# A change to a kernel

A Trainium2 kernel in Tile for eight cores. Each change is traced through the code before it is run; then its result is given, and at the end why.

## The inputs

From the reference program:

~~~python
kernel_name = 'mk_adaln_d1_jaxref_r8_6d157e'
~~~

The reference program's inputs, by name, type and shape, before any split over the cores:

~~~text
L0_attn_x: bfloat16 [2, 1024, 128]
L0_attn_Wk: bfloat16 [128, 128]
L0_attn_Wq: bfloat16 [128, 128]
L0_attn_Wv: bfloat16 [128, 128]
L0_attn_Wo: bfloat16 [128, 128]
L0_attn_bo: bfloat16 [128]
L0_attn_kln_w: bfloat16 [8]
L0_attn_kln_b: bfloat16 [8]
L0_attn_qln_w: bfloat16 [8]
L0_attn_qln_b: bfloat16 [8]
L0_ffn_router_w: bfloat16 [128, 8]
L0_ffn_w1: bfloat16 [8, 128, 512]
L0_ffn_b1: bfloat16 [8, 512]
L0_ffn_w2: bfloat16 [8, 512, 128]
L0_ffn_b2: bfloat16 [8, 128]
L0_c: bfloat16 [2, 128]
L0_wmod: bfloat16 [128, 768]
~~~

## The kernel

This version passes the check below.

~~~python
import numpy as np
import ml_dtypes
import concourse.bass as bass
import concourse.tile as tile
from concourse import mybir
from concourse.kernels.custom_comms.mesh import tile_mesh_allgather_device
F32 = mybir.dt.float32
BF = mybir.dt.bfloat16
U32 = mybir.dt.uint32
ACT = mybir.ActivationFunctionType
OP = mybir.AluOpType
AX = mybir.AxisListType
ENG = mybir.EngineType
GROUPS = [list(range(8))]
P = 128
EPS = 1e-5
ACT_EXPERTS = (1, 3, 5)
def input_shard_spec():
    return {
        "L0_attn_x": ("core_a", None, None),
        "L0_c": ("core_a", None),
    }
def _const_table():
    p = np.arange(P)
    ident = np.eye(P)
    cen = ident - (p[:, None] // 8 == p[None, :] // 8) / 8.0
    blk8 = (p[:, None] // 8 == p[None, :] // 8) / 8.0
    strict = (p[:, None] < p[None, :]) * 1.0
    hm = (p[:, None] // 8 == np.arange(16)[None, :]) * 1.0
    io = np.broadcast_to(np.arange(8.0)[None, :], (P, 8))
    sel = np.array([[0.0 if q % 8 in ACT_EXPERTS else 1.0] for q in p])
    return np.concatenate([ident, cen, blk8, strict, hm, io, sel, sel], 1).astype(ml_dtypes.bfloat16)
def _core_table():
    out = np.zeros((8, P, 56))
    k = np.arange(P)
    m = np.arange(32)
    for pid in range(8):
        b, j = pid // 4, pid % 4
        out[pid, :, :32] = np.where(k[:, None] <= 4 * m[None, :] + j, 3.0e38, 0.0)
        for r in range(8):
            rb, rj = r // 4, r % 4
            out[pid, :, 32 + r] = rb == b
            out[pid, :, 40 + r] = rb == b and rj <= j
            out[pid, :, 48 + r] = rb < b
    return out.astype(ml_dtypes.bfloat16)
def kernel(tc: tile.TileContext, ins: dict, outs: list) -> None:
    nc = tc.nc
    x = ins["L0_attn_x"]
    out = outs[0]
    pid = nc.partition_id()
    j = pid % 4
    ctab = nc.inline_tensor(_const_table(), name="ctab")
    ptab = nc.inline_tensor(_core_table(), name="ptab")
    with (
        tc.tile_pool(name="cst", bufs=1) as cst,
        tc.tile_pool(name="wk", bufs=2) as wk,
        tc.tile_pool(name="pp", bufs=4) as pp,
        tc.tile_pool(name="sc", bufs=2, space=bass.MemoryType.PSUM) as scp,
        tc.tile_pool(name="nd", bufs=1, space=bass.MemoryType.PSUM) as ndp,
        tc.tile_pool(name="yp", bufs=1, space=bass.MemoryType.PSUM) as ypp,
        tc.tile_pool(name="mm", bufs=2, space=bass.MemoryType.PSUM) as mmp,
    ):
        xa = cst.tile([P, 8, P], BF, name="xa")
        x3 = x[0].rearrange("(k p) d -> p k d", p=P)
        cT = cst.tile([P, 1], BF, name="cT")
        ct = cst.tile([P, 4 * P + 26], BF, name="ct")
        wmod = cst.tile([P, 6 * P], BF, name="wmod")
        wkq = cst.tile([P, 2, P], BF, name="wkq")
        wv = cst.tile([P, P], BF, name="wv")
        nc.sync.dma_start(xa[:, 0:2, :], x3[:, 0:2, :])
        nc.scalar.dma_start(xa[:, 2:4, :], x3[:, 2:4, :])
        nc.scalar.dma_start(cT[:], ins["L0_c"][:, :].rearrange("a d -> d a"))
        nc.sync.dma_start(ct[:], ctab[:, :])
        nc.sync.dma_start(wmod[:, 0 : 2 * P], ins["L0_wmod"][:, 0 : 2 * P])
        nc.sync.dma_start(wkq[:, 0, :], ins["L0_attn_Wk"][:, :])
        nc.sync.dma_start(wkq[:, 1, :], ins["L0_attn_Wq"][:, :])
        nc.sync.dma_start(xa[:, 4:8, :], x3[:, 4:8, :])
        nc.sync.dma_start(wv[:], ins["L0_attn_Wv"][:, :])
        nc.sync.dma_start(wmod[:, 2 * P : 6 * P], ins["L0_wmod"][:, 2 * P : 6 * P])
        ident = ct[:, 0:P]
        cen = ct[:, P : 2 * P]
        blk8 = ct[:, 2 * P : 3 * P]
        strict = ct[:, 3 * P : 4 * P]
        hmask = ct[:, 4 * P : 4 * P + 16]
        eidx = ct[:, 4 * P + 16 : 4 * P + 24]
        esel = ct[0:8, 4 * P + 24 : 4 * P + 25]
        lnw = cst.tile([P, 4], BF, name="lnw")
        for i, n in enumerate(["L0_attn_kln_w", "L0_attn_qln_w", "L0_attn_qln_b"]):
            src = ins[n][:]
            nc.gpsimd.dma_start(
                lnw[:, i : i + 1],
                bass.AP(tensor=src.tensor, offset=src.offset, ap=[[0, 16], [1, 8], [1, 1]]),
            )
        pt = cst.tile([P, 56], BF, name="pt")
        nc.sync.dma_start(pt[:], ptab[bass.ds(pid, 1), :, :].rearrange("a p f -> (a p) f"))
        cmask = pt[:, 0:32]
        wo = cst.tile([P, P], BF, name="wo")
        nc.sync.dma_start(wo[:], ins["L0_attn_Wo"][:, :])
        bo = cst.tile([P, P], BF, name="bo")
        nc.sync.dma_start(bo[:], ins["L0_attn_bo"][:].partition_broadcast(P))
        xq = cst.tile([P, 2, P], BF, name="xq")
        nc.sync.dma_start(
            xq[:].unsqueeze(2),
            x[0].rearrange("(q p j) d -> p q j d", q=2, j=4)[:, :, bass.ds(j, 1), :],
        )
        rw = cst.tile([P, 8], BF, name="rw")
        nc.sync.dma_start(rw[:], ins["L0_ffn_router_w"][:, :])
        b1n = cst.tile([8, 512], BF, name="b1n")
        nc.sync.dma_start(b1n[:], ins["L0_ffn_b1"][:, :])
        b2t = cst.tile([8, P], BF, name="b2t")
        nc.sync.dma_start(b2t[:], ins["L0_ffn_b2"][:, :])
        w1 = cst.tile([P, 8, 512], BF, name="w1")
        w2 = cst.tile([P, 8, 4, P], BF, name="w2")
        for e in range(0, 8, 2):
            nc.sync.dma_start(w1[:, e : e + 2, :], ins["L0_ffn_w1"][e : e + 2].rearrange("e d f -> d e f"))
            nc.sync.dma_start(
                w2[:, e : e + 2], ins["L0_ffn_w2"][e : e + 2].rearrange("e (p t) d -> p e t d", t=4)
            )
        w1v = w1[:].rearrange("p e (f t) -> p e t f", t=4)
        order = tc.manual_schedule(engines={ENG.PE, ENG.Activation, ENG.DVE})
        order.__enter__()
        nc.scalar.preload_act_table_set("natural_log_exp_and_others")
        wz = cst.tile([P, 512], BF, name="wz")
        nc.vector.memset(wz[:], 0.0)
        def warm(k, n=512):
            wp = ypp.tile([P, 512], F32, tag="yp", name="wp")
            for _ in range(k):
                nc.tensor.matmul(wp[:, 0:n], wz[:, 0:P], wz[:, 0:n], start=True, stop=True)
        epsc = cst.tile([P, 1], F32, name="epsc")
        nc.vector.memset(epsc[:], EPS)
        c01 = cst.tile([P, 2, 2], F32, name="c01")
        nc.vector.memset(c01[:, :, 0:1], 0.0)
        nc.vector.memset(c01[:, :, 1:2], 1.0)
        vx = cst.tile([P, 8, 16, 9], BF, name="vx")
        nc.vector.memset(vx[:, :, :, 8:9], 1.0)
        pbd = cst.tile([P, 3, 2, 8, P], BF, name="pbd")
        for i in range(3):
            nc.vector.memset(pbd[:, i, :, :, 0 : 32 * (i + 1)], 0.0)
        ones = cst.tile([P, P], BF, name="ones")
        nc.gpsimd.memset(ones[:], 1.0)
        hmx = cst.tile([P, 16, P], BF, name="hmx")
        for hh in range(2):
            nc.gpsimd.tensor_copy(
                hmx[:, 8 * hh : 8 * hh + 8], hmask[:, 8 * hh : 8 * hh + 8].unsqueeze(2).to_broadcast([P, 8, P])
            )
        qsc = cst.tile([P, 2], F32, name="qsc")
        kws = wk.tile([P, 1], F32, name="kws")
        nc.gpsimd.tensor_scalar(kws[:], lnw[:, 0:1], 8.0 ** -0.5, None, OP.mult)
        nc.gpsimd.tensor_tensor(qsc[:], lnw[:, 1:3], kws[:].to_broadcast([P, 2]), OP.mult)
        st = wk.tile([P, 8, 6], F32, name="st")
        mv = wk.tile([P, 8, 2], F32, name="mv")
        rs = wk.tile([P, 8], F32, name="rs")
        xn = cst.tile([P, 8, P], BF, name="xn")
        hT = cst.tile([P, 8, P], BF, name="hT")
        def ln_stats(hf):
            for kt in range(4 * hf, 4 * hf + 4):
                nc.vector.bn_stats(st[:, kt, :], xa[:, kt, :])
            for kt in range(4 * hf, 4 * hf + 4):
                nc.vector.bn_aggr(mv[:, kt, :], st[:, kt, :])
        def ln_rs(hf):
            ks = slice(4 * hf, 4 * hf + 4)
            nc.scalar.activation(rs[:, ks], mv[:, ks, 1], ACT.Ln, bias=epsc[:])
            nc.scalar.activation(rs[:, ks], rs[:, ks], ACT.Exp, scale=-0.5)
        def ln_xn(eng, kt):
            eng.tensor_scalar(
                xn[:, kt, :], xa[:, kt, :], mv[:, kt, 0:1], rs[:, kt : kt + 1], OP.subtract, OP.mult
            )
        def ln_tp(kt, tp):
            nc.tensor.transpose(tp[:, kt % 4, :], xn[:, kt, :], ident)
        def ln_h(k0, k1, tp):
            nc.vector.tensor_scalar(
                hT[:, k0:k1, :], tp[:, k0 % 4 : k0 % 4 + k1 - k0, :], mc[:, 1:2], mc[:, 0:1], OP.mult, OP.add
            )
        se = wk.tile([P, 1], F32, name="se")
        sil = cst.tile([P, 1], BF, name="sil")
        mc = cst.tile([P, 4], F32, name="mc")
        def modulation(g):
            modc = mmp.tile([P, 2], F32, tag="mm", name="modc")
            for n in range(2):
                i = 3 * g + n
                nc.tensor.matmul(modc[:, n : n + 1], wmod[:, i * P : (i + 1) * P], sil[:], start=True, stop=True)
            nc.vector.tensor_tensor(mc[:, 2 * g : 2 * g + 2], modc[:], c01[:, 0, :], OP.add)
        gg = cst.tile([P, 2, P], F32, name="gg")
        wog = cst.tile([P, P], BF, name="wog")
        xqg = cst.tile([P, 2, P], F32, name="xqg")
        silb = cst.tile([P, P], BF, name="silb")
        def gates(g):
            modr = mmp.tile([P, P], F32, tag="mm", name="modr")
            nc.tensor.matmul(modr[:], silb[:], wmod[:, (2 + 3 * g) * P : (3 + 3 * g) * P], start=True, stop=True)
            mr = wk.tile([P, P], F32, name="mr")
            nc.vector.tensor_copy(mr[:], modr[:])
            sg = wk.tile([P, P], F32, name="sg")
            ab = wk.tile([P, P], F32, name="ab")
            nc.gpsimd.tensor_scalar(sg[:], mr[:], 0.0, 2.0, OP.is_ge, OP.mult)
            nc.gpsimd.tensor_scalar(sg[:], sg[:], -1.0, None, OP.add)
            nc.gpsimd.tensor_tensor(ab[:], sg[:], mr[:], OP.mult)
            nc.gpsimd.tensor_scalar(ab[:], ab[:], 0.25, None, OP.max)
            nc.gpsimd.tensor_tensor(gg[:, g, :], sg[:], ab[:], OP.mult)
            if g == 0:
                nc.gpsimd.tensor_tensor(wog[:], wo[:], gg[:, 0, :], OP.mult)
                bog = wk.tile([P, P], F32, name="bog")
                nc.gpsimd.tensor_tensor(bog[:], bo[:], gg[:, 0, :], OP.mult)
                for qt in range(2):
                    nc.gpsimd.tensor_tensor(xqg[:, qt, :], xq[:, qt, :], bog[:], OP.add)
        wT = cst.tile([P, 2, P], BF, name="wT")
        wc = cst.tile([P, 2, P], BF, name="wc")
        kT = cst.tile([P, 8, P], BF, name="kT")
        qp = cst.tile([P, 2, P], BF, name="qp")
        qm = cst.tile([P, 2, 16, P], BF, name="qm")
        hTj = hT[:].rearrange("p k (m j) -> p k m j", j=4)
        class KProj:
            def __init__(self, k0, k1, pool, tag):
                self.k0, self.k1, self.n = k0, k1, (k1 - k0) * P
                self.pool, self.tag = pool, tag
            def mm(self):
                self.ps = self.pool.tile([P, 2, self.n], F32, tag=self.tag, name="kps")
                nc.tensor.matmul(
                    self.ps[:, 0, :],
                    wc[:, 0, :],
                    hT[:, self.k0 : self.k1, :].rearrange("p a b -> p (a b)"),
                    start=True,
                    stop=True,
                )
            def sq(self):
                self.sqt = wk.tile([P, self.n], BF, tag="sq", name="sq")
                nc.scalar.activation(self.sqt[:], self.ps[:, 0, :], ACT.Square)
            def var(self):
                nc.tensor.matmul(self.ps[:, 1, :], blk8, self.sqt[:], start=True, stop=True)
            def ln(self):
                self.rk = wk.tile([P, self.n], F32, tag="rk", name="rk")
                nc.scalar.activation(self.rk[:], self.ps[:, 1, :], ACT.Ln, bias=epsc[:])
            def exp(self):
                nc.scalar.activation(self.rk[:], self.rk[:], ACT.Exp, scale=-0.5)
            def mul(self):
                nc.vector.tensor_tensor(
                    kT[:, self.k0 : self.k1, :].rearrange("p a b -> p (a b)"), self.ps[:, 0, :], self.rk[:], OP.mult
                )
        class QProj(KProj):
            def __init__(self, qt):
                KProj.__init__(self, 0, 1, mmp, "mm")
                self.qt = qt
            def mm(self):
                self.ps = mmp.tile([P, 2, P], F32, tag="mm", name="qps")
                nc.tensor.matmul(
                    self.ps[:, 0, :].rearrange("p (a b c) -> p a b c", b=32, c=1),
                    wc[:, 1, :],
                    hTj[:, 4 * self.qt : 4 * self.qt + 4, :, bass.ds(j, 1)],
                    start=True,
                    stop=True,
                )
            def mul(self):
                qh = wk.tile([P, P], F32, name="qh")
                nc.vector.tensor_tensor(qh[:], self.ps[:, 0, :], self.rk[:], OP.mult)
                nc.vector.tensor_scalar(qp[:, self.qt, :], qh[:], qsc[:, 0:1], qsc[:, 1:2], OP.mult, OP.add)
        def mask_q(qt, h0, h1, eng=nc.vector):
            eng.tensor_tensor(
                qm[:, qt, h0:h1, :],
                qp[:, qt, :].unsqueeze(1).to_broadcast([P, h1 - h0, P]),
                hmx[:, h0:h1, :],
                OP.mult,
            )
        class VProj:
            def __init__(self, hf):
                self.hf = hf
            def mm(self):
                pool, tag = (scp, "sc") if self.hf == 0 else (mmp, "mm")
                self.ps = pool.tile([P, 4, P], F32, tag=tag, name="vps")
                for kt in range(4):
                    nc.tensor.matmul(self.ps[:, kt, :], hT[:, 4 * self.hf + kt, :], wv[:], start=True, stop=True)
            def ev(self, act):
                k = 4 * self.hf
                o = vx[:, k : k + 4, :, 0:8].rearrange("p k h i -> p (k h) i")
                i = self.ps[:].rearrange("p k (h i) -> p (k h) i", i=8)
                if act:
                    nc.scalar.activation(o, i, ACT.Copy)
                else:
                    nc.vector.tensor_copy(o, i)
        nd = ndp.tile([P, 2, 16, 9], F32, name="nd")
        units = [(qt, hh, kt) for qt in range(2) for hh in range(2) for kt in range(4 * qt + 4)]
        spt = {}
        ppt = {}
        def scores(u, c):
            qt, hh, kt = units[u]
            m0 = max(0, 32 * (kt - 4 * qt))
            if u == 0:
                spt[u, c] = (
                    mmp.tile([P, 4, P], F32, tag="mm", name="s0")
                    if c == 0
                    else ypp.tile([P, 4, P], F32, tag="yp", name="s0")
                )[:]
            elif c == 0:
                s = scp.tile([P, 8, P], F32, tag="sc", name="s")
                spt[u, 0], spt[u, 1] = s[:, 0:4], s[:, 4:8]
                spt[u] = s
            nc.tensor.matmul(
                spt[u, c][:, :, m0:P],
                kT[:, kt, :],
                qm[:, qt, 8 * hh + 4 * c : 8 * hh + 4 * c + 4, m0:P],
                start=True,
                stop=True,
            )
        def expo(u):
            qt, hh, kt = units[u]
            i = kt - 4 * qt
            m0 = max(0, 32 * i)
            if i <= 0:
                pb = pp.tile([P, 8, P], BF, tag="pb", name="pb")[:]
            else:
                pb = pbd[:, i - 1, hh]
            if u == 0:
                for c in range(2):
                    nc.scalar.activation(pb[:, 4 * c : 4 * c + 4, :], spt[u, c], ACT.Exp)
            else:
                nc.scalar.activation(pb[:, :, m0:P], spt.pop(u)[:, :, m0:P], ACT.Exp)
            ppt[u] = pb
        def causal(u):
            qt, hh, kt = units[u]
            i = kt - 4 * qt
            if i >= 0:
                pb = ppt[u]
                nc.vector.tensor_tensor(
                    pb[:, :, 32 * i : 32 * i + 32],
                    pb[:, :, 32 * i : 32 * i + 32],
                    cmask.unsqueeze(1).to_broadcast([P, 8, 32]),
                    OP.min,
                )
        def av(u):
            qt, hh, kt = units[u]
            pb = ppt.pop(u)
            for h in range(8):
                nc.tensor.matmul(
                    nd[:, qt, 8 * hh + h, :],
                    pb[:, h, :],
                    vx[:, kt, 8 * hh + h, :],
                    start=(hh, kt, h) == (0, 0, 0),
                    stop=(hh, kt, h) == (1, 4 * qt + 3, 7),
                    skip_group_check=True,
                )
        x1 = cst.tile([P, 2, P], F32, name="x1")
        h2T = cst.tile([P, 2, P], BF, name="h2T")
        em = cst.tile([P, 2, 8], BF, name="em")
        em32 = cst.tile([P, 2, 8], F32, name="em32")
        gk = cst.tile([P, 2], F32, name="gk")
        acc = cst.tile([P, 2, P], F32, name="acc")
        class Post:
            def __init__(self, qt):
                self.qt = qt
            def norm(self):
                rd = wk.tile([P, 16], F32, name="rd")
                nc.vector.reciprocal(rd[:], nd[:, self.qt, :, 8])
                self.o = wk.tile([P, 16, 8], BF, name="o")
                nc.vector.tensor_tensor(
                    self.o[:], nd[:, self.qt, :, 0:8], rd[:].unsqueeze(2).to_broadcast([P, 16, 8]), OP.mult
                )
            def tr(self):
                otp = mmp.tile([P, P], BF, tag="mm", name="otp")
                nc.tensor.transpose(otp[:], self.o[:].rearrange("p h i -> p (h i)"), ident)
                self.oT = wk.tile([P, P], BF, name="oT")
                nc.vector.tensor_copy(self.oT[:], otp[:])
            def wo(self):
                op = mmp.tile([P, P], F32, tag="mm", name="op")
                nc.tensor.matmul(op[:], self.oT[:], wog[:], start=True, stop=True)
                xr = x1[:, self.qt, :]
                nc.vector.tensor_tensor(xr, op[:], xqg[:, self.qt, :], OP.add)
                s2 = wk.tile([P, 6], F32, name="s2")
                self.m2 = wk.tile([P, 2], F32, name="m2")
                nc.vector.bn_stats(s2[:], xr)
                nc.vector.bn_aggr(self.m2[:], s2[:])
            def ln(self):
                self.r2 = wk.tile([P, 1], F32, name="r2")
                nc.scalar.activation(self.r2[:], self.m2[:, 1:2], ACT.Ln, bias=epsc[:])
                nc.scalar.activation(self.r2[:], self.r2[:], ACT.Exp, scale=-0.5)
            def hn(self):
                self.h = wk.tile([P, P], BF, name="hn")
                nc.vector.tensor_scalar(
                    self.h[:], x1[:, self.qt, :], self.m2[:, 0:1], self.r2[:], OP.subtract, OP.mult
                )
            def tr2(self):
                tp = mmp.tile([P, P], BF, tag="mm", name="tp2")
                nc.tensor.transpose(tp[:], self.h[:], ident)
                nc.vector.tensor_scalar(h2T[:, self.qt, :], tp[:], mc[:, 3:4], mc[:, 2:3], OP.mult, OP.add)
        class Route:
            def __init__(self, qt):
                self.qt = qt
            def mm(self):
                self.lg = mmp.tile([P, 8], F32, tag="mm", name="lg")
                nc.tensor.matmul(self.lg[:], h2T[:, self.qt, :], rw[:], start=True, stop=True)
            def pick(self):
                qt = self.qt
                self.ls = wk.tile([P, 8], F32, name="ls")
                nc.vector.tensor_copy(self.ls[:], self.lg[:])
                mx = wk.tile([P, 8], F32, name="mx")
                nc.vector.max(mx[:], self.ls[:])
                ix = wk.tile([P, 8], U32, name="ix")
                nc.vector.max_index(ix[:], mx[:], self.ls[:])
                self.nmx = wk.tile([P, 1], F32, name="nmx")
                nc.vector.tensor_scalar(self.nmx[:], mx[:, 0:1], -1.0, None, OP.mult)
                ixf = wk.tile([P, 1], F32, name="ixf")
                nc.vector.tensor_copy(ixf[:], ix[:, 0:1])
                nc.vector.tensor_scalar(em[:, qt, :], eidx, ixf[:], None, OP.is_equal)
                nc.gpsimd.tensor_copy(em32[:, qt, :], em[:, qt, :])
            def gate(self):
                ex = wk.tile([P, 8], F32, name="ex")
                sm = wk.tile([P, 1], F32, name="sm")
                nc.scalar.activation(ex[:], self.ls[:], ACT.Exp, bias=self.nmx[:], accum_out=sm[:])
                nc.vector.reciprocal(gk[:, self.qt : self.qt + 1], sm[:])
            def bias(self):
                etp = mmp.tile([8, P], BF, tag="mm", name="etp")
                nc.tensor.transpose(etp[:], em[:, self.qt, :], ident)
                self.eT = wk.tile([8, P], BF, name="eT")
                nc.vector.tensor_copy(self.eT[:], etp[:])
            def bias2(self):
                yb = mmp.tile([P, P], F32, tag="mm", name="yb")
                nc.tensor.matmul(yb[:], self.eT[:], cb[:, self.qt, :], start=True, stop=True)
                nc.scalar.activation(acc[:, self.qt, :], yb[:], ACT.Copy)
        b1t = cst.tile([P, 8, 4], BF, name="b1t")
        b1f = cst.tile([P, 8, 4], F32, name="b1f")
        nb1 = cst.tile([P, 8, 4], F32, name="nb1")
        cb = cst.tile([8, 2, P], BF, name="cb")
        es = cst.tile([8, 1], F32, name="es")
        idf = cst.tile([P, P], F32, name="idf")
        bsb = cst.tile([P, 8], F32, name="bsb")
        def bias_in():
            btp0 = mmp.tile([P, 4, 8], BF, tag="mm", name="btp0")
            for t in range(4):
                nc.tensor.transpose(btp0[:, t, :], b1n[:].rearrange("e (f t) -> e t f", t=4)[:, t, :], ident[0:8, 0:8])
            nc.vector.tensor_copy(b1t[:].rearrange("p e t -> p t e"), btp0[:])
            nc.gpsimd.tensor_scalar(nb1[:], b1t[:], -1.0, None, OP.mult)
            nc.gpsimd.tensor_copy(b1f[:], b1t[:])
            nc.gpsimd.tensor_copy(idf[:], ident)
            nc.gpsimd.tensor_copy(es[:], esel)
        def bias_mid():
            bps = mmp.tile([P, 8], F32, tag="mm", name="bps")
            for e in range(8):
                for f in range(4):
                    nc.tensor.matmul(bps[:, e : e + 1], w2[:, e, f, :], b1t[:, e, f : f + 1], start=f == 0, stop=f == 3)
            nc.vector.tensor_copy(bsb[:], bps[:])
        def bias_out():
            btp = mmp.tile([8, P], F32, tag="mm", name="btp")
            nc.tensor.transpose(btp[:], bsb[:], idf[:])
            nc.vector.tensor_tensor(cb[:, 0, :], btp[:], b2t[:], OP.add)
            nc.vector.scalar_tensor_tensor(cb[:, 1, :], btp[:], es[:], b2t[:], OP.mult, OP.add)
        hps = {}
        def moe_up(qt, e, act):
            hp = mmp.tile([P, 4, P], F32, tag="mm", name="hp")
            h1 = wk.tile([P, 4, P], BF, name="h1", bufs=4)
            for f in range(4):
                nc.tensor.matmul(hp[:, f, :], w1v[:, e, f, :], h2T[:, qt, :], start=True, stop=True)
            if act:
                for f in range(4):
                    nc.scalar.activation(h1[:, f, :], hp[:, f, :], ACT.Relu, bias=b1f[:, e, f : f + 1])
            else:
                nc.vector.tensor_tensor(
                    h1[:], hp[:], nb1[:, e, :].unsqueeze(2).to_broadcast([P, 4, P]), OP.max
                )
            hps[qt, e] = h1
        def moe_down(qt, e):
            h1 = hps.pop((qt, e))
            yp = ypp.tile([P, P], F32, tag="yp", name="yp")
            for f in range(4):
                nc.tensor.matmul(yp[:], h1[:, f, :], w2[:, e, f, :], start=f == 0, stop=f == 3)
            nc.vector.scalar_tensor_tensor(
                acc[:, qt, :], yp[:], em32[:, qt, e : e + 1], acc[:, qt, :], OP.mult, OP.add
            )
        q0, q1 = QProj(0), QProj(1)
        ka, kb = KProj(0, 2, mmp, "mm"), KProj(2, 4, scp, "sc")
        kc, kd = KProj(4, 6, mmp, "mm"), KProj(6, 8, mmp, "mm")
        v0, v1 = VProj(0), VProj(1)
        warm(8)
        nc.scalar.activation(se[:], cT[:], ACT.Exp, scale=-1.0)
        ln_stats(0)
        ln_rs(0)
        nc.vector.tensor_scalar(se[:], se[:], 1.0, None, OP.add)
        nc.vector.reciprocal(se[:], se[:])
        nc.vector.tensor_tensor(sil[:], se[:], cT[:], OP.mult)
        ln_xn(nc.vector, 0)
        modulation(0)
        wtp = scp.tile([P, 2, P], BF, tag="sc", name="wtp")
        for a in range(2):
            nc.tensor.transpose(wtp[:, a, :], wkq[:, a, :], ident)
        nc.scalar.activation(wT[:], wtp[:], ACT.Copy)
        tpa = mmp.tile([P, 4, P], BF, tag="mm", name="tpa")
        tpb = mmp.tile([P, 4, P], BF, tag="mm", name="tpb")
        warm(1)
        ln_tp(0, tpa)
        ln_xn(nc.vector, 1)
        ln_tp(1, tpa)
        ln_xn(nc.vector, 2)
        wcp = scp.tile([P, 2, P], F32, tag="sc", name="wcp")
        for a in range(2):
            nc.tensor.matmul(wcp[:, a, :], wT[:, a, :], cen, start=True, stop=True)
        nc.scalar.activation(wc[:], wcp[:], ACT.Copy)
        ln_tp(2, tpb)
        ln_h(0, 2, tpa)
        ln_xn(nc.vector, 3)
        warm(1)
        ln_tp(3, tpb)
        ln_h(2, 4, tpb)
        nc.vector.tensor_copy(silb[:], sil[:].to_broadcast([P, P]))
        warm(1)
        ka.mm()
        q0.mm()
        kb.mm()
        v0.mm()
        ka.sq()
        q0.sq()
        ka.var()
        q0.var()
        warm(5)
        ln_stats(1)
        v0.ev(False)
        ka.ln()
        q0.ln()
        ka.exp()
        q0.exp()
        kb.sq()
        kb.var()
        warm(2)
        ka.mul()
        q0.mul()
        mask_q(0, 0, 4)
        mask_q(0, 4, 8)
        mask_q(0, 8, 16, nc.gpsimd)
        ln_rs(1)
        kb.ln()
        kb.exp()
        scores(0, 0)
        scores(0, 1)
        kb.mul()
        scores(1, 0)
        scores(1, 1)
        for kt in range(4, 8):
            ln_xn(nc.vector, kt)
        tp1 = {}
        def hf1_tp():
            tp1[0] = mmp.tile([P, 4, P], BF, tag="mm", name="tp1")
            for kt in range(4, 8):
                ln_tp(kt, tp1[0])
        p0, p1, r0, r1 = Post(0), Post(1), Route(0), Route(1)
        todo = {
            0: [hf1_tp],
            1: [lambda: ln_h(4, 8, tp1[0]), q1.mm],
            2: [q1.sq, q1.var],
            3: [q1.ln],
            4: [q1.exp, q1.mul, lambda: mask_q(1, 0, 8), lambda: mask_q(1, 8, 16, nc.gpsimd), v1.mm, lambda: gates(0)],
            5: [lambda: v1.ev(False), lambda: modulation(1)],
            6: [kc.mm],
            7: [kc.sq, kc.var, kd.mm],
            8: [kc.ln, kd.sq, kd.var],
            9: [kc.exp, kc.mul, kd.ln, p0.norm],
            10: [kd.exp, kd.mul, p0.tr, bias_in],
            11: [p0.wo, bias_mid],
            12: [p0.ln, p0.hn, bias_out, lambda: gates(1)],
            13: [p0.tr2],
            14: [r0.mm, r0.pick],
            15: [r0.gate, r0.bias],
            16: [r0.bias2],
        }
        up_at = {14: 0, 15: 1, 16: 2, 17: 3, 18: 4, 19: 5, 20: 6, 22: 7}
        dn_at = {16: [0], 17: [1], 18: [2], 19: [3], 20: [4], 21: [5], 22: [6]}
        n = len(units)
        for u in range(n):
            if u >= 1 and u + 1 < n:
                scores(u + 1, 0)
                scores(u + 1, 1)
            expo(u)
            causal(u)
            if u >= 1:
                av(u - 1)
            for f in todo.get(u, []):
                f()
            if u in up_at:
                moe_up(0, up_at[u], False)
            for e in dn_at.get(u, []):
                moe_down(0, e)
        av(n - 1)
        p1.norm()
        p1.tr()
        moe_down(0, 7)
        p1.wo()
        p1.ln()
        p1.hn()
        p1.tr2()
        r1.mm()
        moe_up(1, 0, False)
        r1.pick()
        moe_up(1, 1, True)
        r1.gate()
        r1.bias()
        r1.bias2()
        for e in range(2, 10):
            if e < 8:
                moe_up(1, e, e in ACT_EXPERTS)
            moe_down(1, e - 2)
        order.__exit__(None, None, None)
        eall = cst.tile([P, 8, 16], BF, name="eall")
        tile_mesh_allgather_device(
            tc, eall[:], em[:].rearrange("p q e -> p (q e)"), "R p f -> S p R f", replica_groups=GROUPS
        )
        ew = wk.tile([P, 3, 16, 8], F32, name="ew")
        esb = wk.tile([P, 3, 16], BF, name="esb")
        for i in range(3):
            nc.gpsimd.tensor_tensor(
                ew[:, i],
                eall[:].rearrange("p r f -> p f r"),
                pt[:, 32 + 8 * i : 40 + 8 * i].unsqueeze(1).to_broadcast([P, 16, 8]),
                OP.mult,
            )
        for w in (4, 2, 1):
            nc.gpsimd.tensor_tensor(ew[:, :, :, 0:w], ew[:, :, :, 0:w], ew[:, :, :, w : 2 * w], OP.add)
        nc.gpsimd.tensor_copy(esb[:], ew[:, :, :, 0])
        pps = mmp.tile([P, 2, 8], F32, tag="mm", name="pps")
        ppf = pps[:].rearrange("p q e -> p (q e)")
        nc.tensor.matmul(ppf, strict, esb[:, 0, :], start=True, stop=False, skip_group_check=True)
        nc.tensor.matmul(ppf, ident, esb[:, 1, :], start=False, stop=False, skip_group_check=True)
        for qt in range(2):
            for q2 in range(2):
                nc.tensor.matmul(
                    pps[:, qt, :], ones[:], esb[:, 2, 8 * q2 : 8 * q2 + 8], start=False, stop=False, skip_group_check=True
                )
        nc.tensor.matmul(pps[:, 1, :], ones[:], esb[:, 0, 0:8], start=False, stop=True, skip_group_check=True)
        yq = cst.tile([P, 2, P], BF, name="yq")
        yall = cst.tile([P, 2, 8, P], BF, name="yall")
        ov = out.rearrange("b (q p j) d -> q p b j d", q=2, j=4)
        pj = wk.tile([P, 2, 8], F32, name="pj")
        pos = wk.tile([P, 2], F32, name="pos")
        g2 = wk.tile([P, 2], F32, name="g2")
        nc.vector.tensor_tensor(pj[:], pps[:], em32[:], OP.mult)
        nc.vector.tensor_reduce(pos[:], pj[:], AX.X, OP.add)
        nc.vector.tensor_scalar(pos[:], pos[:], 256.5, None, OP.is_le)
        nc.vector.tensor_tensor(g2[:], pos[:], gk[:], OP.mult)
        for qt in range(2):
            yt = wk.tile([P, P], F32, name="yt")
            nc.vector.scalar_tensor_tensor(yt[:], acc[:, qt, :], g2[:, qt : qt + 1], gg[:, 1, :], OP.mult, OP.mult)
            nc.vector.tensor_tensor(yq[:, qt, :], yt[:], x1[:, qt, :], OP.add)
            tile_mesh_allgather_device(tc, yall[:, qt], yq[:, qt, :], "R p f -> S p R f", replica_groups=GROUPS)
            for b in range(2):
                [nc.sync, nc.scalar][b].dma_start(ov[qt, :, b], yall[:, qt, 4 * b : 4 * b + 4, :])
~~~

## The check

Each version is built for the chip and then run in the instruction-level simulator with its race detector on. The run must end, and the outputs must be finite and agree with the reference within bounds. A version can fail by a data race, a semaphore race, a deadlock, NaN or inf, wrong values, a read of memory that it has not written, or a refusal by the build. The simulator fills memory that was never written with NaN and refuses most reads of bytes that still belong to an earlier tile. Tile gives a tile its slot at its first write; tiles of one tag take their slots in the order in which the code first writes them, while other ready work may be reordered; a deadlock over slots is found when the kernel is built.

## Change 1, to the kernel above

~~~diff
--- before.py
+++ after.py
@@ -14,7 +14,7 @@
 GROUPS = [list(range(8))]
 P = 128
 EPS = 1e-5
-ACT_EXPERTS = (1, 3, 5)
+ACT_EXPERTS = ((7,), (0, 2, 4))
 def input_shard_spec():
     return {
         "L0_attn_x": ("core_a", None, None),
@@ -28,8 +28,8 @@
     strict = (p[:, None] < p[None, :]) * 1.0
     hm = (p[:, None] // 8 == np.arange(16)[None, :]) * 1.0
     io = np.broadcast_to(np.arange(8.0)[None, :], (P, 8))
-    sel = np.array([[0.0 if q % 8 in ACT_EXPERTS else 1.0] for q in p])
-    return np.concatenate([ident, cen, blk8, strict, hm, io, sel, sel], 1).astype(ml_dtypes.bfloat16)
+    sel = np.array([[0.0 if q % 8 in s else 1.0 for s in ACT_EXPERTS] for q in p])
+    return np.concatenate([ident, cen, blk8, strict, hm, io, sel], 1).astype(ml_dtypes.bfloat16)
 def _core_table():
     out = np.zeros((8, P, 56))
     k = np.arange(P)
@@ -83,7 +83,7 @@
         strict = ct[:, 3 * P : 4 * P]
         hmask = ct[:, 4 * P : 4 * P + 16]
         eidx = ct[:, 4 * P + 16 : 4 * P + 24]
-        esel = ct[0:8, 4 * P + 24 : 4 * P + 25]
+        esel = ct[0:8, 4 * P + 24 : 4 * P + 26]
         lnw = cst.tile([P, 4], BF, name="lnw")
         for i, n in enumerate(["L0_attn_kln_w", "L0_attn_qln_w", "L0_attn_qln_b"]):
             src = ins[n][:]
@@ -184,11 +184,13 @@
         wog = cst.tile([P, P], BF, name="wog")
         xqg = cst.tile([P, 2, P], F32, name="xqg")
         silb = cst.tile([P, P], BF, name="silb")
+        grow = {}
+        def gates_mm(g):
+            grow[g] = mmp.tile([P, P], F32, tag="mm", name="modr")
+            nc.tensor.matmul(grow[g][:], silb[:], wmod[:, (2 + 3 * g) * P : (3 + 3 * g) * P], start=True, stop=True)
         def gates(g):
-            modr = mmp.tile([P, P], F32, tag="mm", name="modr")
-            nc.tensor.matmul(modr[:], silb[:], wmod[:, (2 + 3 * g) * P : (3 + 3 * g) * P], start=True, stop=True)
             mr = wk.tile([P, P], F32, name="mr")
-            nc.vector.tensor_copy(mr[:], modr[:])
+            nc.vector.tensor_copy(mr[:], grow[g][:])
             sg = wk.tile([P, P], F32, name="sg")
             ab = wk.tile([P, P], F32, name="ab")
             nc.gpsimd.tensor_scalar(sg[:], mr[:], 0.0, 2.0, OP.is_ge, OP.mult)
@@ -249,9 +251,10 @@
                     stop=True,
                 )
             def mul(self):
-                qh = wk.tile([P, P], F32, name="qh")
-                nc.vector.tensor_tensor(qh[:], self.ps[:, 0, :], self.rk[:], OP.mult)
-                nc.vector.tensor_scalar(qp[:, self.qt, :], qh[:], qsc[:, 0:1], qsc[:, 1:2], OP.mult, OP.add)
+                self.qh = wk.tile([P, P], F32, name="qh")
+                nc.vector.tensor_tensor(self.qh[:], self.ps[:, 0, :], self.rk[:], OP.mult)
+            def aff(self):
+                nc.vector.tensor_scalar(qp[:, self.qt, :], self.qh[:], qsc[:, 0:1], qsc[:, 1:2], OP.mult, OP.add)
         def mask_q(qt, h0, h1, eng=nc.vector):
             eng.tensor_tensor(
                 qm[:, qt, h0:h1, :],
@@ -263,7 +266,7 @@
             def __init__(self, hf):
                 self.hf = hf
             def mm(self):
-                pool, tag = (scp, "sc") if self.hf == 0 else (mmp, "mm")
+                pool, tag = (scp, "sc") if self.hf == 0 else (ypp, "yp")
                 self.ps = pool.tile([P, 4, P], F32, tag=tag, name="vps")
                 for kt in range(4):
                     nc.tensor.matmul(self.ps[:, kt, :], hT[:, 4 * self.hf + kt, :], wv[:], start=True, stop=True)
@@ -318,7 +321,8 @@
             i = kt - 4 * qt
             if i >= 0:
                 pb = ppt[u]
-                nc.vector.tensor_tensor(
+                eng = nc.gpsimd if 20 <= u < 23 else nc.vector
+                eng.tensor_tensor(
                     pb[:, :, 32 * i : 32 * i + 32],
                     pb[:, :, 32 * i : 32 * i + 32],
                     cmask.unsqueeze(1).to_broadcast([P, 8, 32]),
@@ -413,11 +417,23 @@
                 yb = mmp.tile([P, P], F32, tag="mm", name="yb")
                 nc.tensor.matmul(yb[:], self.eT[:], cb[:, self.qt, :], start=True, stop=True)
                 nc.scalar.activation(acc[:, self.qt, :], yb[:], ACT.Copy)
+        rk_in = cst.tile([P, 8, P], BF, name="rk_in")
+        rk_row = cst.tile([P, 8, P], BF, name="rk_row")
+        rk_all = cst.tile([P, 8, P], BF, name="rk_all")
+        def rank_weights():
+            def bc(k):
+                return pt[:, 32 + 8 * k : 40 + 8 * k].unsqueeze(2).to_broadcast([P, 8, P])
+            on, ii = (t.unsqueeze(1).to_broadcast([P, 8, P]) for t in (strict, ident))
+            nc.gpsimd.tensor_tensor(rk_in[:], on, bc(0), OP.mult)
+            nc.gpsimd.tensor_tensor(rk_all[:], ii, bc(1), OP.mult)
+            nc.gpsimd.tensor_tensor(rk_in[:], rk_in[:], rk_all[:], OP.add)
+            nc.gpsimd.tensor_copy(rk_row[:], bc(0))
+            nc.gpsimd.tensor_copy(rk_all[:], bc(2))
         b1t = cst.tile([P, 8, 4], BF, name="b1t")
         b1f = cst.tile([P, 8, 4], F32, name="b1f")
         nb1 = cst.tile([P, 8, 4], F32, name="nb1")
         cb = cst.tile([8, 2, P], BF, name="cb")
-        es = cst.tile([8, 1], F32, name="es")
+        es = cst.tile([8, 2], F32, name="es")
         idf = cst.tile([P, P], F32, name="idf")
         bsb = cst.tile([P, 8], F32, name="bsb")
         def bias_in():
@@ -438,11 +454,13 @@
         def bias_out():
             btp = mmp.tile([8, P], F32, tag="mm", name="btp")
             nc.tensor.transpose(btp[:], bsb[:], idf[:])
-            nc.vector.tensor_tensor(cb[:, 0, :], btp[:], b2t[:], OP.add)
-            nc.vector.scalar_tensor_tensor(cb[:, 1, :], btp[:], es[:], b2t[:], OP.mult, OP.add)
+            for qt in range(2):
+                nc.vector.scalar_tensor_tensor(cb[:, qt, :], btp[:], es[:, qt : qt + 1], b2t[:], OP.mult, OP.add)
         hps = {}
-        def moe_up(qt, e, act):
-            hp = mmp.tile([P, 4, P], F32, tag="mm", name="hp")
+        def moe_up(qt, e):
+            act = e in ACT_EXPERTS[qt]
+            pool, tag = (mmp, "mm") if qt == 0 else (scp, "sc")
+            hp = pool.tile([P, 4, P], F32, tag=tag, name="hp")
             h1 = wk.tile([P, 4, P], BF, name="h1", bufs=4)
             for f in range(4):
                 nc.tensor.matmul(hp[:, f, :], w1v[:, e, f, :], h2T[:, qt, :], start=True, stop=True)
@@ -456,7 +474,8 @@
             hps[qt, e] = h1
         def moe_down(qt, e):
             h1 = hps.pop((qt, e))
-            yp = ypp.tile([P, P], F32, tag="yp", name="yp")
+            pool, tag = (mmp, "mm") if qt == 1 and e % 2 else (ypp, "yp")
+            yp = pool.tile([P, P], F32, tag=tag, name="yp")
             for f in range(4):
                 nc.tensor.matmul(yp[:], h1[:, f, :], w2[:, e, f, :], start=f == 0, stop=f == 3)
             nc.vector.scalar_tensor_tensor(
@@ -513,51 +532,53 @@
         q0.ln()
         ka.exp()
         q0.exp()
+        nc.scalar.activation(rs[:, 4:8], mv[:, 4:8, 1], ACT.Ln, bias=epsc[:])
         kb.sq()
+        nc.scalar.activation(rs[:, 4:8], rs[:, 4:8], ACT.Exp, scale=-0.5)
         kb.var()
         warm(2)
         ka.mul()
         q0.mul()
+        ln_xn(nc.vector, 4)
+        q0.aff()
+        ln_xn(nc.vector, 5)
         mask_q(0, 0, 4)
         mask_q(0, 4, 8)
         mask_q(0, 8, 16, nc.gpsimd)
-        ln_rs(1)
         kb.ln()
         kb.exp()
         scores(0, 0)
         scores(0, 1)
         kb.mul()
+        ln_xn(nc.vector, 6)
+        ln_xn(nc.vector, 7)
         scores(1, 0)
         scores(1, 1)
+        tp1 = mmp.tile([P, 4, P], BF, tag="mm", name="tp1")
         for kt in range(4, 8):
-            ln_xn(nc.vector, kt)
-        tp1 = {}
-        def hf1_tp():
-            tp1[0] = mmp.tile([P, 4, P], BF, tag="mm", name="tp1")
-            for kt in range(4, 8):
-                ln_tp(kt, tp1[0])
+            ln_tp(kt, tp1)
+        ln_h(4, 8, tp1)
         p0, p1, r0, r1 = Post(0), Post(1), Route(0), Route(1)
         todo = {
-            0: [hf1_tp],
-            1: [lambda: ln_h(4, 8, tp1[0]), q1.mm],
+            0: [],
+            1: [q1.mm],
             2: [q1.sq, q1.var],
-            3: [q1.ln],
-            4: [q1.exp, q1.mul, lambda: mask_q(1, 0, 8), lambda: mask_q(1, 8, 16, nc.gpsimd), v1.mm, lambda: gates(0)],
-            5: [lambda: v1.ev(False), lambda: modulation(1)],
-            6: [kc.mm],
-            7: [kc.sq, kc.var, kd.mm],
-            8: [kc.ln, kd.sq, kd.var],
-            9: [kc.exp, kc.mul, kd.ln, p0.norm],
-            10: [kd.exp, kd.mul, p0.tr, bias_in],
-            11: [p0.wo, bias_mid],
-            12: [p0.ln, p0.hn, bias_out, lambda: gates(1)],
-            13: [p0.tr2],
-            14: [r0.mm, r0.pick],
-            15: [r0.gate, r0.bias],
-            16: [r0.bias2],
+            3: [q1.ln, q1.exp, q1.mul, q1.aff, lambda: gates_mm(0)],
+            4: [lambda: mask_q(1, 0, 8), v1.mm],
+            5: [lambda: gates(0), lambda: mask_q(1, 8, 16, nc.gpsimd)],
+            6: [lambda: v1.ev(False), kc.mm],
+            7: [kc.sq, kc.var, lambda: modulation(1)],
+            8: [kc.ln, kd.mm, p0.norm],
+            9: [kc.exp, kc.mul, kd.sq, kd.var, p0.tr, rank_weights],
+            10: [kd.ln, kd.exp, p0.wo, bias_in],
+            11: [kd.mul, p0.ln, p0.hn],
+            12: [p0.tr2, bias_mid],
+            13: [r0.mm, r0.pick, bias_out],
+            14: [r0.gate, r0.bias, lambda: gates_mm(1)],
+            15: [r0.bias2, lambda: gates(1)],
         }
-        up_at = {14: 0, 15: 1, 16: 2, 17: 3, 18: 4, 19: 5, 20: 6, 22: 7}
-        dn_at = {16: [0], 17: [1], 18: [2], 19: [3], 20: [4], 21: [5], 22: [6]}
+        up_at = {15: 0, 16: 1, 17: 2, 18: 3, 19: 4, 20: 5, 22: 6}
+        dn_at = {16: [0], 17: [1], 18: [2], 19: [3], 21: [4], 22: [5]}
         n = len(units)
         for u in range(n):
             if u >= 1 and u + 1 < n:
@@ -569,70 +590,72 @@
                 av(u - 1)
             for f in todo.get(u, []):
                 f()
-            if u in up_at:
-                moe_up(0, up_at[u], False)
             for e in dn_at.get(u, []):
                 moe_down(0, e)
+            if u in up_at:
+                moe_up(0, up_at[u])
         av(n - 1)
         p1.norm()
+        moe_up(0, 7)
         p1.tr()
+        moe_down(0, 6)
+        warm(1)
+        p1.wo()
         moe_down(0, 7)
-        p1.wo()
         p1.ln()
         p1.hn()
+        warm(5)
         p1.tr2()
+        warm(2)
         r1.mm()
-        moe_up(1, 0, False)
+        moe_up(1, 0)
         r1.pick()
-        moe_up(1, 1, True)
-        r1.gate()
-        r1.bias()
-        r1.bias2()
-        for e in range(2, 10):
-            if e < 8:
-                moe_up(1, e, e in ACT_EXPERTS)
-            moe_down(1, e - 2)
-        order.__exit__(None, None, None)
         eall = cst.tile([P, 8, 16], BF, name="eall")
         tile_mesh_allgather_device(
             tc, eall[:], em[:].rearrange("p q e -> p (q e)"), "R p f -> S p R f", replica_groups=GROUPS
         )
-        ew = wk.tile([P, 3, 16, 8], F32, name="ew")
-        esb = wk.tile([P, 3, 16], BF, name="esb")
-        for i in range(3):
-            nc.gpsimd.tensor_tensor(
-                ew[:, i],
-                eall[:].rearrange("p r f -> p f r"),
-                pt[:, 32 + 8 * i : 40 + 8 * i].unsqueeze(1).to_broadcast([P, 16, 8]),
-                OP.mult,
-            )
-        for w in (4, 2, 1):
-            nc.gpsimd.tensor_tensor(ew[:, :, :, 0:w], ew[:, :, :, 0:w], ew[:, :, :, w : 2 * w], OP.add)
-        nc.gpsimd.tensor_copy(esb[:], ew[:, :, :, 0])
-        pps = mmp.tile([P, 2, 8], F32, tag="mm", name="pps")
-        ppf = pps[:].rearrange("p q e -> p (q e)")
-        nc.tensor.matmul(ppf, strict, esb[:, 0, :], start=True, stop=False, skip_group_check=True)
-        nc.tensor.matmul(ppf, ident, esb[:, 1, :], start=False, stop=False, skip_group_check=True)
-        for qt in range(2):
-            for q2 in range(2):
-                nc.tensor.matmul(
-                    pps[:, qt, :], ones[:], esb[:, 2, 8 * q2 : 8 * q2 + 8], start=False, stop=False, skip_group_check=True
-                )
-        nc.tensor.matmul(pps[:, 1, :], ones[:], esb[:, 0, 0:8], start=False, stop=True, skip_group_check=True)
+        moe_up(1, 1)
+        r1.gate()
+        r1.bias()
+        r1.bias2()
         yq = cst.tile([P, 2, P], BF, name="yq")
         yall = cst.tile([P, 2, 8, P], BF, name="yall")
-        ov = out.rearrange("b (q p j) d -> q p b j d", q=2, j=4)
-        pj = wk.tile([P, 2, 8], F32, name="pj")
-        pos = wk.tile([P, 2], F32, name="pos")
+        ov = out.rearrange("b (q p j) d -> q p b (j d)", q=2, j=4)
+        pps = {}
         g2 = wk.tile([P, 2], F32, name="g2")
-        nc.vector.tensor_tensor(pj[:], pps[:], em32[:], OP.mult)
-        nc.vector.tensor_reduce(pos[:], pj[:], AX.X, OP.add)
-        nc.vector.tensor_scalar(pos[:], pos[:], 256.5, None, OP.is_le)
-        nc.vector.tensor_tensor(g2[:], pos[:], gk[:], OP.mult)
-        for qt in range(2):
+        def rank_mm(q):
+            pps[q] = mmp.tile([P, 8], F32, tag="mm", name="pps")
+            todo = [(rk_in[:, r, :], eall[:, r, 8 * q : 8 * q + 8]) for r in range(8)]
+            todo += [(rk_all[:, r, :], eall[:, r, 8 * i : 8 * i + 8]) for r in range(8) for i in range(2)]
+            if q:
+                todo += [(rk_row[:, r, :], eall[:, r, 0:8]) for r in range(8)]
+            for i, (w, v) in enumerate(todo):
+                nc.tensor.matmul(pps[q][:], w, v, start=i == 0, stop=i == len(todo) - 1)
+        def keep(q):
+            pj = wk.tile([P, 8], F32, name="pj")
+            pos = wk.tile([P, 1], F32, name="pos")
+            nc.vector.scalar_tensor_tensor(
+                pj[:], pps[q][:], 1.0, em32[:, q, :], OP.mult, OP.mult, accum_out=pos[:]
+            )
+            nc.vector.tensor_scalar(
+                g2[:, q : q + 1], pos[:], 256.5, gk[:, q : q + 1], OP.is_le, OP.mult
+            )
+        def finish(q):
             yt = wk.tile([P, P], F32, name="yt")
-            nc.vector.scalar_tensor_tensor(yt[:], acc[:, qt, :], g2[:, qt : qt + 1], gg[:, 1, :], OP.mult, OP.mult)
-            nc.vector.tensor_tensor(yq[:, qt, :], yt[:], x1[:, qt, :], OP.add)
-            tile_mesh_allgather_device(tc, yall[:, qt], yq[:, qt, :], "R p f -> S p R f", replica_groups=GROUPS)
-            for b in range(2):
-                [nc.sync, nc.scalar][b].dma_start(ov[qt, :, b], yall[:, qt, 4 * b : 4 * b + 4, :])
+            nc.vector.scalar_tensor_tensor(yt[:], acc[:, q, :], g2[:, q : q + 1], gg[:, 1, :], OP.mult, OP.mult)
+            nc.vector.tensor_tensor(yq[:, q, :], yt[:], x1[:, q, :], OP.add)
+            tile_mesh_allgather_device(tc, yall[:, q], yq[:, q, :], "R p f -> S p R f", replica_groups=GROUPS)
+            nc.sync.dma_start(ov[q], yall[:, q].rearrange("p (b j) d -> p b (j d)", b=2))
+        for e in range(2, 10):
+            if e < 8:
+                moe_up(1, e)
+            moe_down(1, e - 2)
+            if e == 5:
+                rank_mm(0)
+                rank_mm(1)
+                keep(0)
+            if e == 6:
+                finish(0)
+                keep(1)
+        finish(1)
+        order.__exit__(None, None, None)
~~~

### Trace

1. Hunks in order.
 - ACT_EXPERTS becomes one tuple per q-tile; `sel` has two different columns; `esel` and `es` become [8,2].
 - `gates` splits into `gates_mm` (PE, tag mm) and `gates`. `QProj.mul` splits off `aff`.
 - v1 moves from mm to yp. The causal min for u=20..22 moves to GpSimd.
 - `rk_in`, `rk_row`, `rk_all` are new, 2 KiB per partition each. `bias_out` uses `es` for both q-tiles.
 - `moe_up(1,·)` moves to sc; odd `moe_down(1,·)` moves to mm.
 - `ln_rs(1)` is inlined and ln_xn 4..7 and tp1 move earlier. The `todo`, `up_at`, `dn_at` tables are new.
 - The tail is rewritten: gathers run inside the manual schedule, ranks come from matmuls on `eall`, and each q-tile has one output DMA.

2. Constants. ct holds 4·128 + 16 + 8 + 2 = 4P+26 columns, still the declared width. `esel` takes 4P+24:4P+26. Column 0 is zero for expert 7, column 1 for 0, 2, 4. The DVE path computes max(hp, -b1) = relu(hp+b1) - b1, so those experts need b1@w2 added and Relu experts do not. `moe_up` tests `e in ACT_EXPERTS[qt]`, and `cb[:, qt]` uses `es[:, qt]`; the pairs agree.

3. PSUM banks. sc: 2 slots of [P,8,P] fp32 = 4096 B, 4 banks. nd: 2·16·9·4 = 1152 B, 1 bank. yp: 1. mm: 2. The sum is 8. hp in sc is 2048 B, inside the slot.

4. mm slots at the start. modc, tpa, tpb, ka, q0, s0, tp1, q1. s0 takes ka's slot (`ka.mul` is earlier); tp1 takes q0's (`q0.mul` is earlier); q1 at u=1 takes s0's, read by `expo(0)` at u=0. modr(0) at u=3 follows `ln_h(4, 8, tp1)`.

5. mm slots, middle. Say q1 is in slot A and modr in B. `kc.mm` at u=6 takes A (`q1.mul` was u=3). modc at u=7 takes B, read by `gates(0)` at u=5. `kd.mm` at u=8: kc lives until `kc.mul` at u=9, modc is done, so kd takes B. otp at u=9 follows `kc.mul` and takes A. op at u=10: kd lives until `kd.mul` at u=11, while otp is done, so op takes A again.
 Could op have to wait for B? In strict rotation it would: its DVE add precedes `kd.mul`, which would be a cycle. Slots, however, come from a free pool, and A has been released by the `oT` copy. btp0 then takes A after op's add. No cycle on that rule.

6. mm slots, late. u=11 frees kd. tp2, bps, lg, btp, etp are each consumed at once. modr(1) at u=14 is read by `gates(1)` at u=15; yb takes the other slot. The following hp tiles are drained by their own max. In the tail: hp(0,7), otp, op, tp2, lg, etp, yb, yp(1,1), yp(1,3), pps0, pps1. At e=5 yp(1,3) is consumed before the ranks; `keep(0)` frees pps0 and `keep(1)` at e=6 frees pps1, before yp(1,5) at e=7. Two slots suffice.

7. yp and sc. s0 c=1 is read by `expo(0)`; v1.mm at u=4, ev at u=6; the next yp is `moe_down(0,0)` at u=16. Tail `warm` tiles sit between consumed yp tiles. sc: s1 takes v0's slot after `v0.ev`, s2 takes kb's after `kb.mul`; hp(1,0) comes after unit 23's exp. All closed by program order.

8. h1 has 4 buffers. Up 0 at u=15, then down/up alternate; the most live is two (up 5 at u=20 with 4 until u=21). Phase 1 holds three at e=2. Fits.

9. Producers before consumers. rs[4:8]: `ln_stats(1)` precedes Ln and Exp, which precede `ln_xn(4)`. `q0.aff` precedes `mask_q(0,...)`. q1 mask: halves at u=4 and u=5, scores(8) at u=7, scores(16) at u=15. kc.mul u=9 before scores(12) at u=11; kd.mul u=11 before scores(14) at u=13. v1.ev u=6 before av(12) at u=13. modulation(1) u=7 before tr2 at u=12. bias_in 10, bias_mid 12, bias_out 13, bias2 15, first down 16. wog from u=5 before wo at u=10.

10. nd. p0.norm at u=8 runs after av(7), the last qt=0 unit, and before av(8), whose start clears only bits of the shared bank, not data. The DVE read and the later PE write of that bank are serialised by Tile.

11. GpSimd causal. Units 20, 21, 22 are qt=1, hh=1, i=0, 1, 2; pb, pbd and cmask are SBUF. GpSimd cannot reach PSUM, as the Trainium skill says on PSUM; none of its new operands lies there. The order exp, min, av follows from tile dependencies.

12. Ranks. `rk_in[r]` = strict·(rb==b) + ident·(rb==b and rj<=j); `rk_all` is scratch, then overwritten by bc(2) after its last read; `rk_row` = bc(0). The old sum was strict·esb0 + ident·esb1 + ones·esb2 over both halves, plus ones·esb0[0:8] for qt=1. rank_mm(0) has 24 matmuls and rank_mm(1) has 32, with the same terms; entries are 0 or 1, exact in bf16. One start per own bank, then accumulation.

13. `keep`. pps is the only PSUM tensor input; em32 is SBUF. `accum_out=pos` must be a sum over 8 entries. Which reduction the builder gives is not printed and the Trainium skill does not say for this instruction; no fault can be drawn from it. gk[:,1] is written by `r1.gate` and gk[:,0] at u=14, both earlier. is_le then mult with gk equals the old pair.

14. Tail ordering. `finish(0)` at e=6 needs acc[:,0] (closed by `moe_down(0,7)`) and g2[:,0]. `finish(1)` follows down(1,7). The em gather follows `r1.pick`, which wrote em[:,1]. Every core runs the gathers in the same order. The helper's body is not printed; its use inside `manual_schedule` cannot be judged. The fixed engines are PE, ACT and DVE, and the output DMA is on sync.

15. Output view. ov[q] is [P,2,512] with (j d) contiguous; yall rank r = 4b+j viewed as (b j). Same mapping as the old four-rank slices.

16. Space. 6 KiB added, ew and esb removed; large tiles are w1 8, w2 8, qm 8, pbd 12, pp 8 KiB, far below 208 KiB.

17. Weighing. No certain fault was found. The riskiest place is op's slot at u=10, closed by the otp copy into `self.oT` releasing a slot to the free pool; next are the `accum_out` reduction and the gather inside the manual order. The forecast is a pass.

Verdict before the run: it passes the check (chance of passing: 75 in 100).

### Result

The version was refused by the build.

~~~text
AssertionError: tensor_tensor on nc.gpsimd: min with in0 dt.bfloat16, in1 dt.bfloat16 and out dt.bfloat16 has no Pool-engine datapath: with a floating-point out the Pool engine runs only pow, or add, subtract and mult on floating-point inputs (neuron-cc: NCC_IBIR766 "the Pool engine only supports pow/add/subtract/mult for float TensorTensor", or NCC_IXCG966 / NCC_IXCG083 when in0 is a 32- or 64-bit integer); use nc.vector.tensor_tensor
~~~

## Trying a fix

The message refuses a `tensor_tensor` on `nc.gpsimd` with `min`, where in0, in1 and out are all bfloat16: with a floating-point output the Pool engine has only pow, add, subtract and mult. In `causal`, the added `eng = nc.gpsimd if 20 <= u < 23 else nc.vector` sends `OP.min` on `pb` and `cmask`, both BF tiles, to that engine for three units. Unit 20 comes first, with i = 0. Step 11 checked only the memory space of these operands. The repair must give the minimum an engine that has it. `cmask` holds 3.0e38 and 0, so a mult on Pool would give other values; the vector engine runs the same instruction in the kernel that passes. The new `rank_weights` uses only mult, add and copies on Pool, and `mask_q` uses mult, so no other tensor_tensor printed here repeats the slip.

~~~diff
--- before.py
+++ after.py
@@ -322,6 +322,5 @@
             if i >= 0:
                 pb = ppt[u]
-                eng = nc.gpsimd if 20 <= u < 23 else nc.vector
-                eng.tensor_tensor(
+                nc.vector.tensor_tensor(
                     pb[:, :, 32 * i : 32 * i + 32],
                     pb[:, :, 32 * i : 32 * i + 32],
~~~

All causal minima return to the vector engine, in the place between `expo` and `av` that they held before, so this refusal cannot recur. No tile, slot or byte is added, and the exp of each unit still precedes its min. The build stopped while tracing unit 20, so the tail was never reached: the gathers inside the manual order, the `accum_out` sum in `keep` and the rank matmuls remain untested. A pass is likelier than not. Chance of passing: 70 in 100.

The patched version passed the check.

The pass confirms that the refused Pool `min` was the only thing between change 1 and the check; the patched version was not run on a chip. The patch cures the fault. It gives up one part of the change, the move of the clamps of units 20 to 22 to GpSimd, and keeps the rest. The forecast's doubts about the gathers, `accum_out` and the rank matmuls named no second fault on this check.

## Why change 1 failed

The deciding rule comes from the builder's message: it lists which operators the Pool engine's `tensor_tensor` may run when the output is floating-point, and a minimum is not among them. Before the change `causal` called `nc.vector.tensor_tensor` for every unit with i >= 0, so the clamp never reached Pool, and every Pool `tensor_tensor` was a mult or an add.

On a chip. The build refuses this version, so no program exists and nothing reaches a chip.

The trace in hindsight. Step 11 left out the deciding check. It reached the right lines, and what it states of memory and order holds, but it tested nothing else: "GpSimd cannot reach PSUM", and "none of its new operands lies there". It never asked whether `OP.min` on bfloat16 is an operation that engine has, so legality was assumed from operand placement. Step 17 then ranked slots, `accum_out` and the gather as the risks, and its forecast of a pass was false.

The printed code held a hint. Every `nc.gpsimd.tensor_tensor` in the first kernel uses `OP.mult` or `OP.add`, and the only `OP.min` ran on `nc.vector`. The `OP.max` in `gates` is a Pool `tensor_scalar`, a different instruction, so it vouched for nothing. That `min` was a new operator for Pool `tensor_tensor` could be seen before the run; the refusal itself needed the builder's rule.

Step 9 holds on the late keys: `kd.mul` at u = 11 precedes scores(14) at u = 13, and so also scores(15) at u = 14.

To carry over. When a change moves an elementwise instruction to GpSimd, check the operator with its dtypes for that exact instruction, as well as the memory its operands lie in. For a floating-point output, Pool `tensor_tensor` takes only pow, or add, subtract and mult on floating-point inputs, so a bfloat16 `min` of two tensors cannot run there; here it belongs on `nc.vector`, as the message advises.
